# Bound of the window-membership test that selects windowed or tile-by-tile edge aggregation

A Trainium2 kernel in raw Bass, reviewed for correctness before it was run.

## The reference

~~~python
import numpy as np
import jax
import jax.numpy as jnp
def _softmax(x, axis=-1):
    return jax.nn.softmax(x, axis=axis)
def _gelu(x):
    return jax.nn.gelu(x, approximate=True)
def _silu(x):
    return jax.nn.silu(x)
def _sigmoid(x):
    return jax.nn.sigmoid(x)
def _layernorm(x, axis=-1, eps=1e-05):
    m = jnp.mean(x, axis=axis, keepdims=True)
    v = jnp.var(x, axis=axis, keepdims=True)
    return (x - m) / jnp.sqrt(v + eps)
def _scatter_add(tgt, idx, src, axis=0):
    return tgt.at[idx].add(src)
def _segment_sum(src, seg, n):
    return jax.ops.segment_sum(src, seg, n)
kernel_name = 'mk_gnn_resnorm_d1_gnn_r8_422397'
def setup_inputs(seed: int=0):
    np.random.seed(seed)
    _w = jnp.asarray
    def _rec_inputs():
        import jax
        import jax.numpy as jnp
        _gk = jax.random.key(seed)
        x = -6.415e-05 + 1 * jax.random.normal(jax.random.fold_in(_gk, 1), (1250, 512), jnp.float32)
        src = jax.random.randint(jax.random.fold_in(_gk, 2), (40000,), 0, 1250, jnp.int32)
        dst = jax.random.randint(jax.random.fold_in(_gk, 3), (40000,), 0, 1250, jnp.int32)
        _o = jnp.argsort(dst, stable=True)
        src = src[_o]
        dst = dst[_o]
        edge_weight1 = -0.00598325 + 0.997157 * jax.random.normal(jax.random.fold_in(_gk, 12), (40000, 1), jnp.float32)
        return (x, src, dst, edge_weight1)
    x, src, dst, edge_weight1 = _rec_inputs()
    def _L0_gnn_setup():
        import jax, jax.numpy as jnp
        import numpy as np
        N, D, E, L = (2500, 512, 20000, 4)
        BN_EPS = 1e-05
        def _gine_layer(x, src, dst, edge_attr, eps, We, be, W1, b1, gamma, beta, W2, b2):
            e = edge_attr @ We + be
            m = jax.nn.relu(x[src] + e)
            agg = jax.ops.segment_sum(m, dst, num_segments=x.shape[0])
            h = ((1.0 + eps) * x + agg) @ W1 + b1
            mu = jnp.mean(h, axis=0)
            var = jnp.mean(jnp.square(h - mu), axis=0)
            h = (h - mu) * jax.lax.rsqrt(var + BN_EPS) * gamma + beta
            h = jax.nn.relu(h)
            return jax.nn.relu(h @ W2 + b2)
        key = jax.random.key(seed)
        ks = jax.random.split(key, 10)
        x = jax.random.normal(ks[0], (N, D), dtype=jnp.float32)
        edge_index = jax.random.randint(ks[1], (2, E), 0, N, dtype=jnp.int64)
        edge_attr = jax.random.normal(ks[2], (E, 1), dtype=jnp.float32)
        s1 = 1.0 / np.sqrt(D)
        params = {'eps': jnp.zeros((L,), jnp.float32), 'We': jax.random.normal(ks[3], (L, 1, D), jnp.float32) * 1.0, 'be': jnp.zeros((L, D), jnp.float32), 'W1': jax.random.normal(ks[4], (L, D, D), jnp.float32) * s1, 'b1': jnp.zeros((L, D), jnp.float32), 'gamma': jnp.ones((L, D), jnp.float32), 'beta': jnp.zeros((L, D), jnp.float32), 'W2': jax.random.normal(ks[5], (L, D, D), jnp.float32) * s1, 'b2': jnp.zeros((L, D), jnp.float32)}
        return {'x': x, 'edge_index': edge_index, 'edge_attr': edge_attr, **params}
    _L0_gnn_all = _L0_gnn_setup()
    _L0_gnn_in = {k: v for k, v in _L0_gnn_all.items() if k in ('eps', 'We', 'be', 'W1', 'b1', 'gamma', 'beta', 'W2', 'b2')}
    del _L0_gnn_all
    return {'x': x, 'src': src, 'dst': dst, 'edge_weight1': edge_weight1, 'L0_gnn_eps': _L0_gnn_in['eps'], 'L0_gnn_We': _L0_gnn_in['We'], 'L0_gnn_be': _L0_gnn_in['be'], 'L0_gnn_W1': _L0_gnn_in['W1'], 'L0_gnn_b1': _L0_gnn_in['b1'], 'L0_gnn_gamma': _L0_gnn_in['gamma'], 'L0_gnn_beta': _L0_gnn_in['beta'], 'L0_gnn_W2': _L0_gnn_in['W2'], 'L0_gnn_b2': _L0_gnn_in['b2']}
def reference(x, src, dst, edge_weight1, L0_gnn_eps, L0_gnn_We, L0_gnn_be, L0_gnn_W1, L0_gnn_b1, L0_gnn_gamma, L0_gnn_beta, L0_gnn_W2, L0_gnn_b2):
    import jax
    import jax.numpy as jnp
    def _L0_gnn_ref(x, edge_index, edge_attr, eps, We, be, W1, b1, gamma, beta, W2, b2):
        import jax, jax.numpy as jnp
        import numpy as np
        N, D, E, L = (2500, 512, 20000, 4)
        BN_EPS = 1e-05
        def _gine_layer(x, src, dst, edge_attr, eps, We, be, W1, b1, gamma, beta, W2, b2):
            e = edge_attr @ We + be
            m = jax.nn.relu(x[src] + e)
            agg = jax.ops.segment_sum(m, dst, num_segments=x.shape[0])
            h = ((1.0 + eps) * x + agg) @ W1 + b1
            mu = jnp.mean(h, axis=0)
            var = jnp.mean(jnp.square(h - mu), axis=0)
            h = (h - mu) * jax.lax.rsqrt(var + BN_EPS) * gamma + beta
            h = jax.nn.relu(h)
            return jax.nn.relu(h @ W2 + b2)
        src, dst = (edge_index[0], edge_index[1])
        for l in range(L):
            x = _gine_layer(x, src, dst, edge_attr, eps[l], We[l], be[l], W1[l], b1[l], gamma[l], beta[l], W2[l], b2[l])
        return x
    edge_index = jnp.stack([src, dst])
    x = _layernorm(x + _L0_gnn_ref(x, edge_index, edge_weight1, L0_gnn_eps, L0_gnn_We, L0_gnn_be, L0_gnn_W1, L0_gnn_b1, L0_gnn_gamma, L0_gnn_beta, L0_gnn_W2, L0_gnn_b2), axis=-1)
    return x
_drawn_inputs = setup_inputs
def setup_inputs(seed=0):
    import zlib
    import numpy as np
    out = dict(_drawn_inputs(seed))
    spreads = {'L0_gnn_eps': (0.0, 2.0),
     'L0_gnn_be': (0.0, 0.1),
     'L0_gnn_b1': (0.0, 2.0),
     'L0_gnn_gamma': (1.0, 0.2),
     'L0_gnn_beta': (0.0, 0.1),
     'L0_gnn_b2': (0.0, 0.1)}
    factors = {}
    for name, (base, spread) in spreads.items():
        noise = np.random.default_rng([zlib.crc32(name.encode()), seed]).standard_normal(out[name].shape)
        drawn = base * np.exp(spread * noise) if base else spread * noise
        out[name] = jnp.asarray(drawn.astype(out[name].dtype))
    for name, factor in factors.items():
        out[name] = (out[name] * factor).astype(out[name].dtype)
    return out
~~~

## The kernel before

This version passed the check below.

~~~python
import concourse.bass as bass
from concourse import mybir
from contextlib import ExitStack
def gnn_layers(nc, x_pad, src_t, dst_t, w_t, We, be, W1, W2, b2, vectors, eps, out):
    fp32 = mybir.dt.float32
    i32 = mybir.dt.int32
    ALU = mybir.AluOpType
    ACT = mybir.ActivationFunctionType
    P = 128
    L, D, _ = W1.shape
    C = D // P
    N = out.shape[0]
    BLOCKS = x_pad.shape[0] // P
    T_PAD = src_t.shape[1]
    EDGES = 32 * N
    WIN, RUN, MARGIN = 64, 8, 16
    PAIR = 2 * RUN
    STEP = 2 * PAIR
    T = -(-EDGES // P)
    LAST = T - (BLOCKS - 1) * STEP
    assert T_PAD == BLOCKS * STEP and STEP * P == P * EDGES // N
    QUADS = STEP // 4
    EPS = 1e-05
    TAIL = N - (BLOCKS - 1) * P + MARGIN
    GUARD = 2 * P
    PLACED = WIN + 2 * MARGIN
    table = nc.dram_tensor("node_table", (N, D), fp32, kind="Internal").ap()
    def quads_of(runs):
        at, quads = 0, []
        for pair, tiles in enumerate(runs):
            for n in range(0, len(tiles), 4):
                quads.append([(4 * len(quads) + k, pair * PAIR + j, j // RUN)
                              for k, j in enumerate(tiles[n:n + 4])])
        return quads
    alternating = [k // 2 + RUN * (k % 2) for k in range(PAIR)]
    FULL = quads_of([alternating, alternating])
    short = [0, RUN] + list(range(1, RUN))
    assert LAST - PAIR == len(short) and FULL[3][0][0] == 12
    FINAL = quads_of([alternating, short])
    FQ = len(FINAL)
    ctx = ExitStack()
    with ctx:
        def sb(name, shape, dt=fp32):
            return ctx.enter_context(nc.sbuf_tensor(name, shape, dt))
        def sem(name):
            return ctx.enter_context(nc.semaphore(name))
        rows = sb("rows", [P, STEP, D])
        onehot = sb("onehot", [P, 2, PAIR, WIN])
        x_now = sb("x_now", [P, BLOCKS, D])
        x_in = sb("x_in", [P, BLOCKS, D])
        hT = sb("hT", [P, C, GUARD - MARGIN + BLOCKS * P])
        W1_sb = sb("W1_sb", [P, C, D])
        W2_sb = sb("W2_sb", [P, C, D])
        b2_bc = sb("b2_bc", [P, D])
        be_bc = sb("be_bc", [P, D])
        We_bc = sb("We_bc", [P, D])
        pair_sb = sb("pair_sb", [P, 2, D])
        carry = sb("carry", [P, D])
        u = sb("u", [P, D])
        uT = sb("uT", [P, C, P])
        src_all = sb("src_all", [P, T_PAD], i32)
        dst_all = sb("dst_all", [P, T_PAD], i32)
        w_all = sb("w_all", [P, T_PAD])
        negw_all = sb("negw_all", [P, T_PAD])
        row_all = sb("row_all", [P, T_PAD])
        local_all = sb("local_all", [P, T_PAD])
        starts = sb("starts", [P, T_PAD])
        outside = sb("outside", [P, T_PAD])
        src_cur = sb("src_cur", [P, STEP], i32)
        negw_cur = sb("negw_cur", [P, STEP])
        cols = sb("cols", [P, 2 * P])
        part = sb("part", [P, 1])
        upper = sb("upper", [P, 1])
        target = sb("target", [P, 1])
        ident = sb("ident", [P, P])
        place = sb("place", [P, 2 * P])
        ones = sb("ones", [P, P])
        node = sb("node", [P, BLOCKS])
        mask = sb("mask", [P, BLOCKS])
        mask_lo = sb("mask_lo", [P, BLOCKS])
        bad = sb("bad", [P, 1])
        ok = sb("ok", [P, 1])
        flag = sb("flag", [1, 1], i32)
        pair_w = sb("pair_w", [P, 2, BLOCKS + 1])
        w_sum = sb("w_sum", [P, BLOCKS])
        w_sum_cur = sb("w_sum_cur", [P, 1])
        vec = sb("vec", [P, 3, C])
        eps_cur = sb("eps_cur", [P, 1])
        eps1 = sb("eps1", [P, 1])
        stats = sb("stats", [P, C, BLOCKS + 1, 6])
        mv = sb("mv", [P, C, 2])
        eps_col = sb("eps_col", [P, 1])
        std = sb("std", [P, C])
        rstd = sb("rstd", [P, C])
        bn_scale = sb("bn_scale", [P, C])
        bn_shift = sb("bn_shift", [P, C])
        bn_bias = sb("bn_bias", [P, C])
        ln_stats = sb("ln_stats", [P, BLOCKS, 6])
        ln_mv = sb("ln_mv", [P, BLOCKS, 2])
        ln_std = sb("ln_std", [P, BLOCKS])
        ln_rstd = sb("ln_rstd", [P, BLOCKS])
        src_one = sb("src_one", [P, 1], i32)
        negw_one = sb("negw_one", [P, 1])
        row_one = sb("row_one", [P, 1])
        onehot_block = sb("onehot_block", [P, P])
        def pb(name, shape):
            return ctx.enter_context(nc.psum_tensor(name, shape, fp32))
        We_ps = pb("We_ps", [P, D])
        pair_ps = [pb(f"pair_ps{h}", [P, D]) for h in range(2)]
        uT_ps = pb("uT_ps", [P, C, P])
        h_ps = pb("h_ps", [P, C, P])
        y_ps = [pb(f"y_ps{b}", [P, D]) for b in range(3)]
        x_loaded = sem("x_loaded")
        tables_loaded = sem("tables_loaded")
        first_loaded = sem("first_loaded")
        iotas = sem("iotas")
        prep = sem("prep")
        masks_ready = sem("masks_ready")
        w_cols_ready = [sem(f"w_cols_ready{h}") for h in range(2)]
        w_onehot_ready = [sem(f"w_onehot_ready{h}") for h in range(2)]
        w_summed = [sem(f"w_summed{h}") for h in range(2)]
        w_copied = sem("w_copied")
        bad_counted = sem("bad_counted")
        w_placed = sem("w_placed")
        flag_ready = sem("flag_ready")
        We_ready = sem("We_ready")
        staged = sem("staged")
        table_written = sem("table_written")
        params_free = sem("params_free")
        params_loaded = sem("params_loaded")
        cols_ready = sem("cols_ready")
        landed = [sem(f"landed{q}") for q in range(QUADS)]
        v_ready = [sem(f"v_ready{q}") for q in range(QUADS)]
        quad_summed = [sem(f"quad_summed{q}") for q in range(QUADS)]
        onehot_ready = sem("onehot_ready")
        pair_copied = [sem(f"pair_copied{h}") for h in range(2)]
        carry_cleared = sem("carry_cleared")
        carry_copied = sem("carry_copied")
        eps_ready = sem("eps_ready")
        u_scaled = sem("u_scaled")
        u_ready = sem("u_ready")
        block_summed = sem("block_summed")
        uT_copied = sem("uT_copied")
        h_summed = sem("h_summed")
        h_copied = sem("h_copied")
        stats_done = sem("stats_done")
        var_ready = sem("var_ready")
        std_ready = sem("std_ready")
        ln_var_ready = sem("ln_var_ready")
        ln_std_ready = sem("ln_std_ready")
        bn_chain = sem("bn_chain")
        bn_ready = sem("bn_ready")
        hr_ready = sem("hr_ready")
        y_summed = sem("y_summed")
        y_added = sem("y_added")
        x_updated = sem("x_updated")
        ln_chain = sem("ln_chain")
        ln_scaled = sem("ln_scaled")
        ln_ready = sem("ln_ready")
        out_written = sem("out_written")
        slow_cols = sem("slow_cols")
        slow_landed = sem("slow_landed")
        slow_chain = sem("slow_chain")
        slow_onehot = sem("slow_onehot")
        slow_summed = sem("slow_summed")
        slow_done = sem("slow_done")
        slow_cleared = sem("slow_cleared")
        slow_u = sem("slow_u")
        waited = sem("waited")
        def y_stage(b):
            return rows[:, b, :]
        def table_stage(b):
            return rows[:, STEP // 2 + b, :]
        SLOW_SUMS = 8
        def real_rows(b):
            lo = MARGIN if b == 0 else 0
            hi = TAIL if b == BLOCKS - 1 else P
            cuts = [lo, hi] if hi % 16 == 0 else [lo, hi - hi % 16, hi]
            return [(a, z, b * P - MARGIN + a) for a, z in zip(cuts, cuts[1:])]
        WRITES = 16 * sum(len(real_rows(b)) for b in range(BLOCKS))
        PARAMS = 16 * 7
        def quad_count(q, l, i):
            return (BLOCKS if q < FQ else BLOCKS - 1) * l + i
        def landed_count(q, l, i):
            if q < FQ - 1:
                return 64 * (BLOCKS * l + i)
            if q == FQ - 1:
                return (64 * (BLOCKS - 1) + 16 * len(FINAL[-1])) * l + 64 * i
            return 64 * (BLOCKS - 1) * l + 64 * i
        def wait_alone(engine, semaphore, value):
            engine.wait_ge(semaphore, value)
            engine.sem_inc(waited, 1)
        block = ctx.enter_context(nc.Block())
        @block.sync
        def _(sp):
            sp.dma_start(dst_all[:, :], dst_t).then_inc(tables_loaded, 16)
            sp.dma_start(w_all[:, :], w_t).then_inc(tables_loaded, 16)
            sp.dma_start(src_all[:, :], src_t).then_inc(tables_loaded, 16)
            sp.dma_start(be_bc[:, :], be[0:1, :].to_broadcast([P, D])).then_inc(first_loaded, 16)
            sp.dma_start(We_bc[:, :], We[0:1, :].to_broadcast([P, D])).then_inc(first_loaded, 16)
            x_blocks = x_pad.rearrange("(b p) d -> p b d", p=P)
            sp.dma_start(x_in[:, :, :], x_blocks).then_inc(x_loaded, 16)
            sp.dma_start(x_now[:, :, :], x_blocks).then_inc(x_loaded, 16)
            def write_table(l):
                for b in range(BLOCKS):
                    sp.wait_ge(staged, BLOCKS * l + b + 1)
                    for a, z, n in real_rows(b):
                        sp.dma_start(table[n:n + z - a, :], rows[a:z, STEP // 2 + b, :]).then_inc(table_written, 16)
            write_table(0)
            with sp.Fori(0, L) as l:
                wait_alone(sp, params_free, 3 * l + 3)
                sp.dma_start(eps_cur[:, :], eps[bass.ds(l, 1), :].to_broadcast([P, 1])).then_inc(params_loaded, 16)
                sp.dma_start(vec[:, :, :], vectors[bass.ds(l, 1), :, :, :].rearrange("o p v c -> p (o v) c")).then_inc(params_loaded, 16)
                sp.dma_start(W1_sb[:, :, :], W1[bass.ds(l, 1), :, :].rearrange("o (c p) d -> p (o c) d", p=P)).then_inc(params_loaded, 16)
                sp.dma_start(W2_sb[:, :, :], W2[bass.ds(l, 1), :, :].rearrange("o (c p) d -> p (o c) d", p=P)).then_inc(params_loaded, 16)
                sp.dma_start(b2_bc[:, :], b2[bass.ds(l, 1), :].to_broadcast([P, D])).then_inc(params_loaded, 16)
                sp.dma_start(be_bc[:, :], be[bass.ds(l + 1, 1), :].to_broadcast([P, D])).then_inc(params_loaded, 16)
                sp.dma_start(We_bc[:, :], We[bass.ds(l + 1, 1), :].to_broadcast([P, D])).then_inc(params_loaded, 16)
                write_table(l + 1)
            for b in range(BLOCKS):
                sp.wait_ge(ln_ready, b + 1)
                for a, z, n in real_rows(b):
                    sp.dma_start(out[n:n + z - a, :], rows[a:z, b, :]).then_inc(out_written, 16)
            sp.wait_ge(table_written, (L + 1) * WRITES)
            sp.wait_ge(out_written, WRITES)
        @block.gpsimd
        def _(pool):
            nc.gpsimd.iota(cols[:, :], [[1, 2 * P]], base=0, channel_multiplier=0,
                           allow_small_or_imprecise_dtypes=True)
            nc.gpsimd.iota(part[:, :], [[0, 1]], base=0, channel_multiplier=1,
                           allow_small_or_imprecise_dtypes=True)
            nc.gpsimd.iota(node[:, :], [[P, BLOCKS]], base=-MARGIN, channel_multiplier=1,
                           allow_small_or_imprecise_dtypes=True)
            nc.gpsimd.iota(starts[:, :], [[WIN // 2, T_PAD // RUN], [0, RUN]], base=0, channel_multiplier=0,
                           allow_small_or_imprecise_dtypes=True).then_inc(iotas, 1)
            def gather(quads, l, i):
                for q, quad in enumerate(quads):
                    if q % 4 == 0:
                        pool.wait_ge(cols_ready, 2 * BLOCKS * l + 2 * i + q // 4 + 1)
                    wait_alone(pool, quad_summed[q], quad_count(q, l, i) + 1)
                    for slot, tile, _ in quad:
                        nc.gpsimd.indirect_dma_start(
                            rows[:, slot, :], None, table[:, :],
                            bass.IndirectOffsetOnAxis(src_cur[:, tile:tile + 1], 0)).then_inc(landed[q], 16)
            pool.wait_ge(flag_ready, 1)
            slow = pool.value_load(flag[0:1, 0:1], min_val=0, max_val=1)
            with pool.Fori(0, L) as l:
                pool.wait_ge(table_written, WRITES * (l + 1))
                wait_alone(pool, x_updated, BLOCKS * l + 1)
                with pool.If(slow == 0):
                    with pool.Fori(0, BLOCKS - 1) as i:
                        gather(FULL, l, i)
                    gather(FINAL, l, BLOCKS - 1)
                with pool.Else():
                    with pool.Fori(0, T) as t:
                        wait_alone(pool, slow_cols, T * l + t + 1)
                        nc.gpsimd.indirect_dma_start(
                            rows[:, 0, :], None, table[:, :],
                            bass.IndirectOffsetOnAxis(src_one[:, 0:1], 0)).then_inc(slow_landed, 16)
                pool.nop()
        @block.scalar
        def _(act):
            act.wait_ge(masks_ready, 1)
            act.wait_ge(first_loaded, 32)
            nc.scalar.copy(We_ps[:, :], We_bc[:, :]).then_inc(We_ready, 1)
            with act.Fori(0, BLOCKS) as i:
                for h in range(2):
                    act.wait_ge(w_summed[h], i + 1)
                    nc.scalar.copy(negw_cur[:, h * PAIR:(h + 1) * PAIR],
                                   negw_all[:, bass.ds(STEP * i + h * PAIR, PAIR)]).then_inc(w_cols_ready[h], 1)
                for h in range(2):
                    act.wait_ge(w_summed[h], i + 2)
                    nc.scalar.mul(pair_w[:, h, bass.ds(i + 1, 1)], y_ps[h][:, 0:1], -1.0).then_inc(w_copied, 1)
            act.wait_ge(x_loaded, 32)
            def move_cols(step, h):
                nc.scalar.copy(src_cur[:, h * PAIR:(h + 1) * PAIR], src_all[:, bass.ds(STEP * step + h * PAIR, PAIR)])
                nc.scalar.copy(negw_cur[:, h * PAIR:(h + 1) * PAIR],
                               negw_all[:, bass.ds(STEP * step + h * PAIR, PAIR)]).then_inc(cols_ready, 1)
            def scale_u(n, i):
                act.wait_ge(block_summed, n + 1)
                nc.scalar.copy(w_sum_cur[:, :], w_sum[:, bass.ds(i, 1)])
                nc.scalar.activation(u[:, :], x_now[:, bass.ds(i, 1), :].rearrange("p o d -> p (o d)"),
                                     ACT.Identity, scale=eps1[:, 0:1]).then_inc(u_scaled, 1)
            def copy_pair(h, n, summed, value):
                act.wait_ge(block_summed, n + 1)
                act.wait_ge(summed, value)
                nc.scalar.copy(pair_sb[:, h, :], pair_ps[h][:, :]).then_inc(pair_copied[h], 1)
            def finish_block(n, i):
                act.wait_ge(block_summed, n + 2)
                act.wait_ge(h_summed, n + 1)
                nc.scalar.copy(uT[:, :, :], uT_ps[:, :, :]).then_inc(uT_copied, 1)
            def finish_h(n, i):
                act.wait_ge(h_summed, n + 2)
                for c in range(C):
                    last = nc.scalar.activation(
                        hT[:, c:c + 1, bass.ds(P * i + GUARD - MARGIN, P)].rearrange("p o n -> p (o n)"),
                        h_ps[:, c, :], ACT.Identity, bias=vec[:, 0, c:c + 1])
                last.then_inc(h_copied, 1)
            act.wait_ge(flag_ready, 1)
            slow = act.value_load(flag[0:1, 0:1], min_val=0, max_val=1)
            with act.Fori(0, L) as l:
                act.wait_ge(params_loaded, PARAMS * (l + 1))
                nc.scalar.activation(eps1[:, :], eps_cur[:, :], ACT.Identity, bias=1.0).then_inc(eps_ready, 1)
                wait_alone(act, eps_ready, l + 1)
                with act.If(slow == 0):
                    move_cols(0, 0)
                    move_cols(0, 1)
                    with act.Fori(0, BLOCKS - 1) as i:
                        n = BLOCKS * l + i
                        scale_u(n, i)
                        act.wait_ge(v_ready[3], quad_count(3, l, i) + 1)
                        move_cols(i + 1, 0)
                        copy_pair(0, n, quad_summed[3], quad_count(3, l, i) + 2)
                        act.wait_ge(v_ready[7], quad_count(7, l, i) + 1)
                        move_cols(i + 1, 1)
                        copy_pair(1, n, quad_summed[7], quad_count(7, l, i) + 2)
                        finish_block(n, i)
                        nc.scalar.copy(carry[3 * P // 4:P, :], pair_sb[3 * P // 4:P, 1, :]).then_inc(carry_copied, 1)
                        finish_h(n, i)
                    i = BLOCKS - 1
                    n = BLOCKS * l + i
                    scale_u(n, i)
                    copy_pair(0, n, quad_summed[3], quad_count(3, l, i) + 2)
                    copy_pair(1, n, quad_summed[FQ - 1], quad_count(FQ - 1, l, i) + 2)
                    finish_block(n, i)
                    finish_h(n, i)
                with act.Else():
                    with act.Fori(0, T) as t:
                        act.wait_ge(slow_done, T * l + t + 1)
                        nc.scalar.copy(src_one[:, :], src_all[:, bass.ds(t, 1)])
                        nc.scalar.copy(row_one[:, :], row_all[:, bass.ds(t, 1)])
                        nc.scalar.copy(negw_one[:, :], negw_all[:, bass.ds(t, 1)]).then_inc(slow_cols, 1)
                    with act.Fori(0, BLOCKS) as i:
                        n = BLOCKS * l + i
                        scale_u(n, i)
                        finish_block(n, i)
                        finish_h(n, i)
                act.wait_ge(var_ready, l + 1)
                nc.scalar.activation(std[:, :], mv[:, :, 1], ACT.Sqrt, bias=eps_col[:, 0:1]).then_inc(std_ready, 1)
                act.wait_ge(bn_ready, l + 1)
                for b in range(BLOCKS):
                    at = GUARD - MARGIN + P * b
                    for c in range(C):
                        last = nc.scalar.activation(hT[:, c, at:at + P], hT[:, c, at:at + P], ACT.Relu,
                                                    bias=bn_bias[:, c:c + 1], scale=bn_scale[:, c:c + 1])
                    last.then_inc(hr_ready, 1)
                nc.scalar.copy(We_ps[:, :], We_bc[:, :]).then_inc(We_ready, 1)
                for b in range(BLOCKS):
                    act.wait_ge(y_added, BLOCKS * l + b + 1)
                    nc.scalar.activation(x_now[:, b, :], y_stage(b), ACT.Relu,
                                         scale=mask[:, b:b + 1]).then_inc(x_updated, 1)
                act.wait_ge(x_updated, BLOCKS * (l + 1) + 1)
                act.sem_inc(params_free, 1)
            for b in range(BLOCKS):
                act.wait_ge(ln_var_ready, b + 1)
                nc.scalar.activation(ln_std[:, b:b + 1], ln_mv[:, b, 1:2], ACT.Sqrt,
                                     bias=eps_col[:, 0:1]).then_inc(ln_std_ready, 1)
        @block.vector
        def _(dve):
            done = [0]
            def then_wait(ins):
                done[0] += 1
                ins.then_inc(prep, 1)
                dve.wait_ge(prep, done[0])
            nc.vector.memset(ones[:, :], 1.0)
            nc.vector.memset(eps_col[:, :], EPS)
            nc.vector.memset(hT[:, :, 0:GUARD], 0.0)
            nc.vector.memset(carry[:, :], 0.0)
            nc.vector.memset(pair_w[:, :, 0:1], 0.0)
            dve.wait_ge(tables_loaded, 48)
            nc.vector.tensor_scalar(row_all[:, :], dst_all[:, :], float(MARGIN), None, ALU.add)
            then_wait(nc.vector.tensor_scalar(negw_all[:, :], w_all[:, :], -1.0, None, ALU.mult))
            dve.wait_ge(iotas, 1)
            nc.vector.tensor_scalar(upper[:, :], part[:, :], float(WIN), -float(WIN - 2 * MARGIN), ALU.is_ge, ALU.mult)
            nc.vector.tensor_scalar(ident[:, :], cols[:, 0:P], part[:, 0:1], None, ALU.is_equal)
            nc.vector.tensor_scalar(mask_lo[:, :], node[:, :], 0.0, None, ALU.is_ge)
            then_wait(nc.vector.tensor_tensor(local_all[:, :], row_all[:, :], starts[:, :], ALU.subtract))
            then_wait(nc.vector.scalar_tensor_tensor(target[:, :], part[:, :], float(WIN), upper[:, :], ALU.add, ALU.add))
            nc.vector.tensor_scalar(place[:, :], cols[:, :], target[:, 0:1], None, ALU.is_equal)
            nc.vector.scalar_tensor_tensor(mask[:, :], node[:, :], float(N), mask_lo[:, :], ALU.is_lt, ALU.mult)
            then_wait(nc.vector.tensor_scalar(outside[:, :], local_all[:, :], 0.0, None, ALU.is_lt))
            nc.vector.scalar_tensor_tensor(outside[:, :], local_all[:, :], float(WIN - 1), outside[:, :],
                                           ALU.is_gt, ALU.add, accum_out=bad[:, :]).then_inc(bad_counted, 1)
            for s in w_summed + quad_summed + pair_copied + [w_copied, carry_copied, block_summed, uT_copied,
                                                             h_summed, h_copied, slow_done, x_updated]:
                dve.sem_inc(s, 1)
            dve.sem_inc(masks_ready, 1)
            dve.wait_ge(x_loaded, 32)
            dve.wait_ge(first_loaded, 32)
            for b in range(BLOCKS):
                nc.vector.tensor_tensor(table_stage(b), x_in[:, b, :], be_bc[:, :], ALU.add).then_inc(staged, 1)
            def make_onehot(i, h, ready):
                nc.vector.tensor_tensor(
                    onehot[:, h, :, :], cols[:, 0:WIN].unsqueeze(1).to_broadcast([P, PAIR, WIN]),
                    local_all[:, bass.ds(STEP * i + h * PAIR, PAIR)].unsqueeze(2).to_broadcast([P, PAIR, WIN]),
                    ALU.is_equal).then_inc(ready, 1)
            with dve.Fori(0, BLOCKS) as i:
                for h in range(2):
                    dve.wait_ge(w_summed[h], i + 1)
                    make_onehot(i, h, w_onehot_ready[h])
            dve.wait_ge(w_placed, 1)
            then_wait(nc.vector.tensor_scalar(ok[:, :], y_ps[2][:, BLOCKS:BLOCKS + 1], 0.0, None, ALU.is_equal))
            nc.vector.tensor_scalar(w_sum[:, :], y_ps[2][:, 0:BLOCKS], ok[:, 0:1], None, ALU.mult)
            nc.vector.tensor_scalar(flag[:, :], ok[0:1, 0:1], 0.0, None, ALU.is_equal).then_inc(flag_ready, 1)
            dve.sem_inc(params_free, 3)
            def messages(quads, q, l, i):
                quad = quads[q]
                dve.wait_ge(landed[q], landed_count(q, l, i) + 16 * len(quad))
                for slot, tile, _ in quad:
                    last = nc.vector.scalar_tensor_tensor(rows[:, slot, :], We_ps[:, :], negw_cur[:, tile:tile + 1],
                                                          rows[:, slot, :], ALU.mult, ALU.max)
                last.then_inc(v_ready[q], 1)
            def finish_u(n, ready):
                dve.wait_ge(u_scaled, n + 1)
                return nc.vector.scalar_tensor_tensor(u[:, :], We_ps[:, :], w_sum_cur[:, 0:1], u[:, :],
                                                      ALU.mult, ALU.add).then_inc(ready, 1)
            def block_stats(n, i):
                dve.wait_ge(h_copied, n + 1)
                for c in range(C):
                    last = nc.vector.bn_stats(stats[:, c, bass.ds(i, 1), :].rearrange("p o s -> p (o s)"),
                                              hT[:, c:c + 1, bass.ds(P * i, P)].rearrange("p o n -> p (o n)"))
                return last
            def edge_step(quads, l, i):
                n = BLOCKS * l + i
                for h in range(2):
                    for q in ([3] if h == 0 else [FQ - 1, 7]):
                        dve.wait_ge(quad_summed[q], quad_count(q, l, i) + 1)
                    make_onehot(i, h, onehot_ready)
                    dve.wait_ge(cols_ready, 2 * BLOCKS * l + 2 * i + h + 1)
                    for q in range(4 * h, min(4 * h + 4, len(quads))):
                        messages(quads, q, l, i)
                        if q == 2:
                            finish_u(n, u_ready)
                        if q == 5:
                            block_stats(n, i)
            dve.wait_ge(flag_ready, 1)
            slow = dve.value_load(flag[0:1, 0:1], min_val=0, max_val=1)
            with dve.Fori(0, L) as l:
                dve.wait_ge(x_updated, BLOCKS * l + 1)
                nc.vector.memset(carry[3 * P // 4:P, :], 0.0).then_inc(carry_cleared, 1)
                wait_alone(dve, We_ready, l + 1)
                with dve.If(slow == 0):
                    with dve.Fori(0, BLOCKS - 1) as i:
                        edge_step(FULL, l, i)
                    edge_step(FINAL, l, BLOCKS - 1)
                with dve.Else():
                    sums = rows[:, SLOW_SUMS:SLOW_SUMS + BLOCKS, :]
                    nc.vector.memset(sums, 0.0).then_inc(slow_cleared, 1)
                    wait_alone(dve, slow_cleared, l + 1)
                    with dve.Fori(0, T) as t:
                        k0 = (2 + BLOCKS) * (T * l + t)
                        dve.wait_ge(slow_landed, 16 * (T * l + t + 1))
                        nc.vector.scalar_tensor_tensor(rows[:, 0, :], We_ps[:, :], negw_one[:, 0:1], rows[:, 0, :],
                                                       ALU.mult, ALU.max).then_inc(slow_chain, 1)
                        dve.wait_ge(slow_chain, k0 + 1)
                        nc.vector.scalar_tensor_tensor(rows[:, 1, :], We_ps[:, :], negw_one[:, 0:1], rows[:, 0, :],
                                                       ALU.mult, ALU.subtract).then_inc(slow_chain, 1)
                        for b in range(BLOCKS):
                            m = BLOCKS * (T * l + t) + b
                            dve.wait_ge(slow_chain, k0 + 2 + b)
                            nc.vector.tensor_scalar(onehot_block[:, :], cols[:, 0:P], float(P * b), row_one[:, 0:1],
                                                    ALU.add, ALU.is_equal).then_inc(slow_onehot, 1)
                            dve.wait_ge(slow_summed, m + 1)
                            nc.vector.tensor_tensor(sums[:, b, :], sums[:, b, :], y_ps[0][:, :],
                                                    ALU.subtract).then_inc(slow_chain, 1)
                        dve.wait_ge(slow_chain, k0 + 2 + BLOCKS)
                        dve.sem_inc(slow_done, 1)
                    with dve.Fori(0, BLOCKS) as i:
                        n = BLOCKS * l + i
                        finish_u(n, slow_u)
                        dve.wait_ge(slow_u, n + 1)
                        nc.vector.tensor_tensor(
                            u[:, :], rows[:, bass.ds(SLOW_SUMS + i, 1), :].rearrange("p o d -> p (o d)"), u[:, :],
                            ALU.add).then_inc(u_ready, 1)
                        block_stats(n, i)
                dve.wait_ge(h_copied, BLOCKS * l + BLOCKS + 1)
                for c in range(C):
                    last = nc.vector.bn_stats(stats[:, c, BLOCKS, :], hT[:, c, GUARD + (BLOCKS - 2) * P:GUARD + N])
                last.then_inc(stats_done, 1)
                wait_alone(dve, stats_done, l + 1)
                for c in range(C):
                    last = nc.vector.bn_aggr(mv[:, c, :], stats[:, c, 2:BLOCKS + 1, :].rearrange("p s k -> p (s k)"))
                last.then_inc(var_ready, 1)
                dve.wait_ge(std_ready, l + 1)
                nc.vector.reciprocal(rstd[:, :], std[:, :]).then_inc(bn_chain, 1)
                dve.wait_ge(bn_chain, 3 * l + 1)
                dve.wait_ge(params_loaded, PARAMS * (l + 1))
                nc.vector.tensor_tensor(bn_scale[:, :], rstd[:, :], vec[:, 1, :], ALU.mult).then_inc(bn_chain, 1)
                dve.wait_ge(bn_chain, 3 * l + 2)
                nc.vector.tensor_tensor(bn_shift[:, :], mv[:, :, 0], bn_scale[:, :], ALU.mult).then_inc(bn_chain, 1)
                dve.wait_ge(bn_chain, 3 * l + 3)
                nc.vector.tensor_tensor(bn_bias[:, :], vec[:, 2, :], bn_shift[:, :], ALU.subtract).then_inc(bn_ready, 1)
                for b in range(BLOCKS):
                    dve.wait_ge(y_summed, BLOCKS * l + b + 1)
                    nc.vector.tensor_tensor(y_stage(b), y_ps[b % 3][:, :], b2_bc[:, :], ALU.add).then_inc(y_added, 1)
                    dve.wait_ge(y_added, BLOCKS * l + b + 1)
                    nc.vector.scalar_tensor_tensor(table_stage(b), y_stage(b), 0.0, be_bc[:, :],
                                                   ALU.max, ALU.add).then_inc(staged, 1)
                dve.wait_ge(staged, BLOCKS * (l + 2))
                dve.sem_inc(params_free, 1)
            dve.wait_ge(x_updated, BLOCKS * L + 1)
            dve.wait_ge(table_written, (L + 1) * WRITES)
            def ln_first(b):
                nc.vector.tensor_tensor(table_stage(b), x_in[:, b, :], x_now[:, b, :], ALU.add).then_inc(ln_chain, 1)
                dve.wait_ge(ln_chain, 2 * b + 1)
                nc.vector.bn_stats(ln_stats[:, b, :], table_stage(b)).then_inc(ln_chain, 1)
                dve.wait_ge(ln_chain, 2 * b + 2)
                nc.vector.bn_aggr(ln_mv[:, b, :], ln_stats[:, b, :]).then_inc(ln_var_ready, 1)
            def ln_second(b):
                dve.wait_ge(ln_std_ready, b + 1)
                nc.vector.reciprocal(ln_rstd[:, b:b + 1], ln_std[:, b:b + 1]).then_inc(ln_scaled, 1)
                dve.wait_ge(ln_scaled, b + 1)
                nc.vector.tensor_scalar(rows[:, b, :], table_stage(b), ln_mv[:, b, 0:1], ln_rstd[:, b:b + 1],
                                        ALU.subtract, ALU.mult).then_inc(ln_ready, 1)
            for b in range(BLOCKS):
                ln_first(b)
                if b:
                    ln_second(b - 1)
            ln_second(BLOCKS - 1)
        @block.tensor
        def _(pe):
            with pe.Fori(0, BLOCKS) as i:
                for h in range(2):
                    pe.wait_ge(w_onehot_ready[h], i + 1)
                    pe.wait_ge(w_cols_ready[h], i + 1)
                    pe.wait_ge(w_copied, 2 * i + 1)
                    for k in range(PAIR):
                        j, win = k // 2 + RUN * (k % 2), k % 2
                        last = nc.tensor.matmul(y_ps[h][WIN * win:WIN * (win + 1), 0:1], onehot[:, h, j, :],
                                                negw_cur[:, h * PAIR + j:h * PAIR + j + 1],
                                                start=(k < 2), stop=(k >= PAIR - 2))
                    last.then_inc(w_summed[h], 1)
            pe.wait_ge(bad_counted, 1)
            nc.tensor.matmul(y_ps[2][:, BLOCKS:BLOCKS + 1], ones[:, :], bad[:, :],
                             start=True, stop=True)
            pe.wait_ge(w_copied, 2 * BLOCKS + 1)
            nc.tensor.matmul(y_ps[2][:, 0:BLOCKS], place[:, WIN:WIN + P], pair_w[:, 0, 1:BLOCKS + 1],
                             start=True, stop=False)
            nc.tensor.matmul(y_ps[2][:, 0:BLOCKS], place[:, 0:P], pair_w[:, 1, 1:BLOCKS + 1],
                             start=False, stop=False)
            nc.tensor.matmul(y_ps[2][:, 0:BLOCKS], place[:, P:2 * P], pair_w[:, 1, 0:BLOCKS],
                             start=False, stop=True).then_inc(w_placed, 1)
            def sum_pair(quads, h, l, i):
                pe.wait_ge(pair_copied[h], BLOCKS * l + i + 1)
                pe.wait_ge(onehot_ready, 2 * BLOCKS * l + 2 * i + h + 1)
                tiles = [t for q in quads[4 * h:4 * h + 4] for t in q]
                firsts = {win: next(t for t in tiles if t[2] == win) for win in (0, 1)}
                lasts = {win: [t for t in tiles if t[2] == win][-1] for win in (0, 1)}
                for q in range(4 * h, min(4 * h + 4, len(quads))):
                    pe.wait_ge(v_ready[q], quad_count(q, l, i) + 1)
                    for t in quads[q]:
                        slot, tile, win = t
                        last = nc.tensor.matmul(pair_ps[h][WIN * win:WIN * (win + 1), :],
                                                onehot[:, h, tile - h * PAIR, :], rows[:, slot, :],
                                                start=(t == firsts[win]), stop=(t == lasts[win]))
                    last.then_inc(quad_summed[q], 1)
            def sum_block(n, l, i, pairs):
                pe.wait_ge(u_ready, n + 1)
                pe.wait_ge(uT_copied, n + 1)
                if pairs:
                    pe.wait_ge(carry_cleared, l + 1)
                    pe.wait_ge(carry_copied, (BLOCKS - 1) * l + i + 1)
                    pe.wait_ge(pair_copied[0], n + 2)
                    pe.wait_ge(pair_copied[1], n + 2)
                for c in range(C):
                    f = slice(c * P, (c + 1) * P)
                    last = nc.tensor.matmul(uT_ps[:, c, :], u[:, f], ident[:, :], start=True, stop=not pairs)
                    if pairs:
                        nc.tensor.matmul(uT_ps[:, c, 0:PLACED], pair_sb[:, 0, f], place[:, WIN:WIN + PLACED],
                                         start=False, stop=False)
                        nc.tensor.matmul(uT_ps[:, c, WIN:P], pair_sb[:, 1, f], place[:, WIN:P],
                                         start=False, stop=False)
                        last = nc.tensor.matmul(uT_ps[:, c, 0:PLACED - WIN], carry[:, f], place[:, P:WIN + PLACED],
                                                start=False, stop=True)
                last.then_inc(block_summed, 1)
                pe.wait_ge(uT_copied, n + 2)
                pe.wait_ge(h_copied, n + 1)
                for c in range(C):
                    for k in range(C):
                        last = nc.tensor.matmul(h_ps[:, c, :], W1_sb[:, k, c * P:(c + 1) * P], uT[:, k, :],
                                                start=(k == 0), stop=(k == C - 1))
                last.then_inc(h_summed, 1)
            pe.wait_ge(flag_ready, 1)
            slow = pe.value_load(flag[0:1, 0:1], min_val=0, max_val=1)
            with pe.Fori(0, L) as l:
                pe.wait_ge(params_loaded, PARAMS * (l + 1))
                with pe.If(slow == 0):
                    with pe.Fori(0, BLOCKS - 1) as i:
                        sum_pair(FULL, 0, l, i)
                        sum_pair(FULL, 1, l, i)
                        sum_block(BLOCKS * l + i, l, i, True)
                    i = BLOCKS - 1
                    sum_pair(FINAL, 0, l, i)
                    sum_pair(FINAL, 1, l, i)
                    sum_block(BLOCKS * l + i, l, i, True)
                with pe.Else():
                    with pe.Fori(0, T) as t:
                        for b in range(BLOCKS):
                            pe.wait_ge(slow_onehot, BLOCKS * (T * l + t) + b + 1)
                            nc.tensor.matmul(y_ps[0][:, :], onehot_block[:, :], rows[:, 1, :],
                                             start=True, stop=True).then_inc(slow_summed, 1)
                    with pe.Fori(0, BLOCKS) as i:
                        sum_block(BLOCKS * l + i, l, i, False)
                for b in range(BLOCKS):
                    pe.wait_ge(hr_ready, BLOCKS * l + b + 1)
                    if b >= 3:
                        pe.wait_ge(y_added, BLOCKS * l + b - 2)
                    at = GUARD - MARGIN + P * b
                    for c in range(C):
                        last = nc.tensor.matmul(y_ps[b % 3][:, :], hT[:, c, at:at + P], W2_sb[:, c, :],
                                                start=(c == 0), stop=(c == C - 1))
                    last.then_inc(y_summed, 1)
                pe.wait_ge(y_summed, BLOCKS * (l + 1))
                pe.sem_inc(params_free, 1)
def kernel(**inputs):
    import numpy as np
    import concourse.bacc as bacc
    from concourse.bass_utils import run_bass_kernel_spmd
    P, STEP, MARGIN = 128, 32, 16
    x = np.asarray(inputs["x"])
    N, D = x.shape
    src, dst, w = (np.asarray(inputs[k]).reshape(-1) for k in ("src", "dst", "edge_weight1"))
    blocks = -(-(N + MARGIN) // P)
    edges = blocks * STEP * P
    def padded(a, size, fill, before=0):
        out = np.full((size,) + a.shape[1:], fill, a.dtype)
        out[before:before + a.shape[0]] = a
        return out
    def by_tile(a, fill):
        return np.ascontiguousarray(padded(a, edges, fill).reshape(-1, P).T)
    We, be, W1, b1, gamma, beta, W2, b2, eps = (
        np.asarray(inputs["L0_gnn_" + k]) for k in ("We", "be", "W1", "b1", "gamma", "beta", "W2", "b2", "eps"))
    L = W1.shape[0]
    vectors = np.stack([v.reshape(L, D // P, P).transpose(0, 2, 1) for v in (b1, gamma, beta)], axis=2)
    arrays = {
        "x_pad": padded(x, blocks * P, 0, before=MARGIN),
        "src_t": by_tile(src, 0),
        "dst_t": by_tile(dst, N),
        "w_t": by_tile(w, 0),
        "We": padded(We.reshape(L, D), L + 1, 0),
        "be": padded(be, L + 1, 0),
        "W1": W1, "W2": W2, "b2": b2,
        "vectors": np.ascontiguousarray(vectors),
        "eps": eps.reshape(L, 1),
    }
    nc = bacc.Bacc("TRN2", target_bir_lowering=False, num_devices=1)
    args = [nc.dram_tensor(name, a.shape, mybir.dt.from_np(a.dtype), kind="ExternalInput").ap()
            for name, a in arrays.items()]
    out = nc.dram_tensor("out", (N, D), mybir.dt.float32, kind="ExternalOutput").ap()
    gnn_layers(nc, *args, out)
    result = run_bass_kernel_spmd(nc, [arrays], core_ids=[0])
    return result.results[0]["out"]
~~~

## The change

The setup counts edges whose destination falls outside the window of their run, and the count picks one of two aggregation paths through `flag`. The change tightens the upper bound of that test, so that these inputs go through the general path. That path gathers one tile of 128 edges at a time and scatters it with a full-width one-hot matmul into all ten blocks. The result should be the same GINE stack plus layer norm.

~~~diff
--- before.py
+++ after.py
@@ -378,9 +378,9 @@
             then_wait(nc.vector.scalar_tensor_tensor(target[:, :], part[:, :], float(WIN), upper[:, :], ALU.add, ALU.add))
             nc.vector.tensor_scalar(place[:, :], cols[:, :], target[:, 0:1], None, ALU.is_equal)
             nc.vector.scalar_tensor_tensor(mask[:, :], node[:, :], float(N), mask_lo[:, :], ALU.is_lt, ALU.mult)
             then_wait(nc.vector.tensor_scalar(outside[:, :], local_all[:, :], 0.0, None, ALU.is_lt))
-            nc.vector.scalar_tensor_tensor(outside[:, :], local_all[:, :], float(WIN - 1), outside[:, :],
+            nc.vector.scalar_tensor_tensor(outside[:, :], local_all[:, :], float(3), outside[:, :],
                                            ALU.is_gt, ALU.add, accum_out=bad[:, :]).then_inc(bad_counted, 1)
             for s in w_summed + quad_summed + pair_copied + [w_copied, carry_copied, block_summed, uT_copied,
                                                              h_summed, h_copied, slow_done, x_updated]:
                 dve.sem_inc(s, 1)
~~~

## The check

The check is the build for the chip, then a run in the instruction-level simulator with its race detector on. The run must end, and the outputs must be finite and agree with the reference within bounds. The ways it can end:

A. it passes
B. a data race: two accesses to the same memory (SBUF, PSUM or DRAM) that nothing orders, a PSUM bank conflict among them
C. a semaphore race: a wait that different increments can meet, or an increment or clear that is not ordered with a wait and can change what the wait sees
D. deadlock or hang: instructions wait on each other for ever, whether the build finds the cycle, the simulator stops, or the run times out
E. NaN or inf turns up in an output or on the way
F. wrong values: finite, but they differ from the reference by more than the check allows
G. a read of memory that was never written or still holds another tile's data, or an access out of bounds
H. the build refuses the kernel: no space, an operand or instruction that the hardware rules do not allow, or a check of the builder such as low-precision accumulation
I. the chip stops the program with an error

## The review, before the run

**What the change does.** N = 1250, BLOCKS = 10, T = 313, L = 4. For tile t, `starts` is 32·(t//8) and the destination row is about 4t + 16. So `local_all` is about 16 + 4·(t%8), and almost every edge exceeds 3. `bad` is positive, `ok` is 0, `w_sum` is 0 and `flag` is 1. All five engines that branch or loop agree on this for every layer, and the `Else` bodies run for the first time. They were already built in the passing version, so the build is not in question.

**Slow-path arithmetic.**
- `rows[:,0]` = max(table, -w·We), and `rows[:,1]` = -w·We - `rows[:,0]` = -relu(x + be + w·We).
- `sums` subtracts the matmul result, so it accumulates the positive message sum.
- The one-hot compares `cols + P*b` with dst + 16, which matches the block layout.
- Padding edges go to row 1266, which is node 1250; it is masked, not written out and outside the batch-norm statistics.
- `w_sum` = 0 removes the fast-path correction from `u`. Values should be right.

**Semaphore counts.**
- `slow_done` starts at 1 and rises once per tile. ACT waits for T·l + t + 1, so `src_one`, `row_one` and `negw_one` are rewritten only after the previous tile is finished.
- `slow_chain` rises 12 per tile, matching `k0 = (2 + BLOCKS) * (T * l + t)`.
- `slow_onehot` and `slow_summed` rise 10 per tile, matching m + 1. They order `onehot_block`, `rows[:,1]` and `y_ps[0]` between DVE and PE in both directions.
- `slow_landed` reaches 16·1252 = 20032, with only one gather in flight at a time.
- `scale_u`, `slow_u`, `u_ready`, `block_summed`, `uT_copied`, `h_summed` and `h_copied` close in both directions. No circular wait was found.

**PSUM.** With `pairs` false, `uT_ps` gets one start-and-stop matmul per column group. `y_ps[0]` is rewritten only after DVE's subtraction. `We_ps` is rewritten only after `bn_ready`.

**Slots of `rows`, the least trusted place.**
- `y_stage` covers slots 0–9.
- `table_stage(b)` is `rows[:, STEP // 2 + b, :]`, slots 16–25.
- The slow path uses slots 0 and 1, plus `sums = rows[:, SLOW_SUMS:SLOW_SUMS + BLOCKS, :]`, slots 8–17.
- Slots 16 and 17 are therefore both `table_stage(0)` and `table_stage(1)` and the last two accumulators.

`write_table(l)` on SP reads slots 16 and 17 by DMA into `table`, with `.then_inc(table_written, 16)`. DVE overwrites them with `nc.vector.memset(sums, 0.0).then_inc(slow_cleared, 1)`. Before that memset DVE waits on `x_updated` at BLOCKS·l + 1, on `We_ready` at l + 1, and once on `flag_ready`.

None of these follows from a completed table DMA. ACT signals `x_updated` and `We_ready` without ever waiting on `table_written`, and `flag_ready` is DVE's own. `staged` orders the DMA after DVE's write but says nothing about when its read ends. The Trainium skill, "DMA: Bandwidth & Descriptors", makes the full completion increment the ordering a kernel has.

Only Pool waits on `table_written` inside the layer loop. Its order reaches DVE through `slow_landed`, which DVE waits on after the memset. In the fast path that same route is enough, because DVE writes `rows` only after `landed`. After the loop DVE does wait on `table_written` before `ln_first` rewrites `table_stage`.

So in layer 0 the reads of slots 16 and 17 and the memset are unordered, and every later layer repeats it. In time the copies of blocks 0 and 1 have probably finished, so the values would likely survive. A detector that follows semaphore ordering should still report a write after an unfinished read.

**Other clashes in `rows`.** Slots 8 and 9 against ACT's read of `y_stage` are covered by `x_updated`. The gather into slot 0 is covered by Pool's waits on `table_written` and `x_updated`.

**Run length.** 12520 scatter matmuls, each with two DVE operations, make the simulation several times longer. A timeout is possible but unlikely.

Chances: A 0.20, B 0.68, C 0.03, D 0.04, E 0.01, F 0.02, G 0.01, H 0.005, I 0.005.

Forecast: B

## The result

The version failed with a data race.

~~~text
RaceCondition: Single-core race (core 0)
WRITE(rows) without proper synchronization with prior op READ(rows) that updates table_written to 32, but this WRITE only waited on table_written >= 0. The prior op is SDMA packets on HWDGE queue of SP (qSPDynamicHW) engines 0,1,2,3,4,5,6,7,8,9,10,11,12,13,14,15 (#8 on engine 0).
Prior Instruction I-62 :  SP DMACopy wait:S[staged]>=2 out=[dt.float32@node_table_set+57344:[[512, 128], [1, 512]]] in=[dt.float32@rows_set+8704:[[16384, 128], [1, 512]]] queue=qSPDynamicHW mode=Copy oob_is_err=True cce_op=AluOpType.bypass single_packet=False ant_dge_precooked=True  update:S[table_written]+=16
Current Instruction I-1229 : DVE Memset out=[dt.float32@rows_set+4096:[[16384, 128], [1, 5120]]] mode=Const constant=0  update:S[slow_cleared]++1
~~~

## The repair

A later version passed the same check. Against the failing version:

~~~diff
--- before.py
+++ after.py
@@ -445,6 +445,7 @@
                     edge_step(FINAL, l, BLOCKS - 1)
                 with dve.Else():
                     sums = rows[:, SLOW_SUMS:SLOW_SUMS + BLOCKS, :]
+                    dve.wait_ge(table_written, WRITES * (l + 1))
                     nc.vector.memset(sums, 0.0).then_inc(slow_cleared, 1)
                     wait_alone(dve, slow_cleared, l + 1)
                     with dve.Fori(0, T) as t:
~~~

## Why

**What the change switched on.** With the upper bound at 3, nearly every real edge counts as outside. A tile's `local_all` values sit near 16 + 4·(t%8). So `bad` is positive, `ok` is 0, `flag` is 1, and every layer takes the `Else` bodies. The fault was already in DVE's `Else` body. The earlier version passed because, as its pass implies, it never ran that body. The edited line touches no memory in a new way.

**The clash in `rows`.** `table_stage(b)` is `rows[:, STEP // 2 + b, :]`, which is slots 16–25. SP copies these slots to `table` in `write_table`, each copy ending in `.then_inc(table_written, 16)`. The slow accumulators are `rows[:, SLOW_SUMS:SLOW_SUMS + BLOCKS, :]` with `SLOW_SUMS = 8`, which is slots 8–17. Slots 16 and 17 belong to both.

**Reading the message.**
- The source `rows_set+8704` is 17·512, slot 17.
- The destination `node_table_set+57344` is 112·512, node 112, the first node of block 1.
- `S[staged]>=2` also fits b = 1 of `write_table(0)`. Blocks 0 and 1 make one copy each, so `table_written` becomes 32.
- The memset starts at 4096 = 8·512 and covers 5120 = 10·512 elements, slots 8–17. This is `nc.vector.memset(sums, 0.0).then_inc(slow_cleared, 1)`, at l = 0 because the reader belongs to `write_table(0)`.

**Why nothing orders them.** Before the memset, DVE has waited on `flag_ready`, on `x_updated` at BLOCKS·l + 1, and on `We_ready` at l + 1. ACT raises the last two (DVE itself raises `x_updated` once in setup), and ACT never waits on `table_written`. `staged` only says that DVE has filled the slot. Pool waits on `table_written`, but that order reaches DVE through `slow_landed`, which DVE waits on after the memset. Hence "only waited on table_written >= 0". Every later layer has the same gap. The windowed path does not, because DVE writes `rows` there only after `landed`.

**The repair.** `dve.wait_ge(table_written, WRITES * (l + 1))` now stands directly before the memset. Block 9 holds 114 rows, cut at 112, so it takes two copies. The total is 11 copies and `WRITES` = 176. At trip l, exactly 176·(l + 1) has been promised, so the wait passes only when every copy of that table version has fully landed. Stopping at 32 would be weaker: eleven copies share the semaphore, and engine increments of later copies could fill the count.

The wait adds no cycle. The copies need `staged` values that DVE gave earlier in its own order, in setup or in the previous layer. From `write_table(1)` on, SP also waits first on `params_free`, at counts raised in setup or at the end of the layer two back. Pool already waits for the same number.

This cures the race rather than hiding it, because the write now follows the completion of the reads. It stands inside the layer loop, so it covers all four layers. The bound of 3 stays, so the repaired run still takes the slow path, and it passed. That also clears the slow path's values and counts for these inputs.

Setting `SLOW_SUMS` to 6 would put the sums in slots 6–15, clear of the table stage, and should also work (not run).

**Not settled.** The evidence does not show whether any table row would have been copied wrongly in the failing run. It also does not show why the detector named block 1 rather than block 0, whose slot 16 is exposed in the same way.

## On a chip

It could do harm: if SP's copy of slot 16 or 17 were still reading when DVE's memset ran, zeros could go into the node table and later gathers would pick them up. The code shows no ordering, and the Trainium skill's "DMA: Bandwidth & Descriptors" says only the full completion increment shows that a DMA's data has landed. The long work in between makes the overlap unlikely in time, and no chip run is shown.

## The review in hindsight

The review forecast B and named the exact pair: SP's table copies out of slots 16 and 17 against the memset of `sums`. The deciding step was to turn each view of `rows` into slot numbers and see that 8–17 and 16–25 overlap. It then listed what DVE had waited on and found that "None of these follows from a completed table DMA." It also traced Pool's wait on `table_written` to the point where it reaches DVE, and saw that this came after the memset. The tool message and the one-line repair agree with all of this.

One small inaccuracy did not affect the result. "All five engines that branch or loop agree on this" is loose: only Pool, ACT, DVE and PE load `flag`, while SP loops without reading it.

## What to carry to other kernels

When a change to a threshold or flag sends execution into a branch that earlier runs skipped, review that whole branch as new code, since a pass shows only that the path not taken builds, not how it runs. Turn every view of a shared buffer into slot ranges and look for overlaps between phases. For each overlap with a DMA source, find what proves that DMA's reads complete before the overwrite, such as a wait on its full completion count, on the overwriting engine or on a chain that reaches it in time. Another engine holding that wait does not help if its signal arrives after the write.
